# A change to a kernel

A Trainium2 kernel in Tile. Each change is traced through the code before it is run; then its result is given, and at the end why.

## The inputs

From the reference program:

~~~python
kernel_name = 'mk_gnn_preln_d4_gnn_r16_eb39a3'
~~~

The reference program's inputs, by name, type and shape:

~~~text
x: float32 [3125, 64]
src: int32 [100000]
dst: int32 [100000]
edge_attr_32: float32 [100000, 32]
edge_attr_64: float32 [100000, 64]
edge_attr_9: float32 [100000, 9]
edge_type_65: int32 [100000]
L0_gnn_Wq0: float32 [64, 64]
L0_gnn_bq0: float32 [64]
L0_gnn_Wk0: float32 [64, 64]
L0_gnn_bk0: float32 [64]
L0_gnn_Wv0: float32 [64, 64]
L0_gnn_bv0: float32 [64]
L0_gnn_We0: float32 [32, 64]
L0_gnn_Ws0: float32 [64, 64]
L0_gnn_bs0: float32 [64]
L0_gnn_Wq1: float32 [64, 64]
L0_gnn_bq1: float32 [64]
L0_gnn_Wk1: float32 [64, 64]
L0_gnn_bk1: float32 [64]
L0_gnn_Wv1: float32 [64, 64]
L0_gnn_bv1: float32 [64]
L0_gnn_We1: float32 [32, 64]
L0_gnn_Ws1: float32 [64, 64]
L0_gnn_bs1: float32 [64]
L0_gnn_Wq2: float32 [64, 64]
L0_gnn_bq2: float32 [64]
L0_gnn_Wk2: float32 [64, 64]
L0_gnn_bk2: float32 [64]
L0_gnn_Wv2: float32 [64, 64]
L0_gnn_bv2: float32 [64]
L0_gnn_We2: float32 [32, 64]
L0_gnn_Ws2: float32 [64, 64]
L0_gnn_bs2: float32 [64]
L0_gnn_prelu_a: float32 []
L1_gnn_Wq: float32 [64, 128]
L1_gnn_Cqk: float32 [64, 9, 128]
L1_gnn_Cv: float32 [64, 9, 128]
L1_gnn_k_w1: float32 [64, 64]
L1_gnn_k_b1: float32 [64]
L1_gnn_k_w2: float32 [64, 128]
L1_gnn_k_b2: float32 [128]
L1_gnn_v_w1: float32 [64, 64]
L1_gnn_v_b1: float32 [64]
L1_gnn_v_w2: float32 [64, 128]
L1_gnn_v_b2: float32 [128]
L1_gnn_W_out: float32 [128, 64]
L1_gnn_W_self: float32 [64, 64]
L1_gnn_gamma: float32 [64]
L1_gnn_beta: float32 [64]
L2_gnn_w1_l: float32 [64, 64]
L2_gnn_b1: float32 [64]
L2_gnn_w1_r: float32 [64, 64]
L2_gnn_w2_l: float32 [64, 64]
L2_gnn_b2: float32 [64]
L2_gnn_w2_r: float32 [64, 64]
L3_gnn_W: float32 [2, 65, 64, 64]
L3_gnn_root: float32 [2, 64, 64]
L3_gnn_bias: float32 [2, 64]
L3_gnn_res_W: float32 [2, 64, 64]
L3_gnn_res_b: float32 [2, 64]
~~~

## The kernel

This version passes the check below. Parts that the changes do not touch are left out, as marked.

~~~python
import math
from contextlib import ExitStack
import concourse.bass as bass
import concourse.tile as tile
from concourse import mybir
from concourse._compat import with_exitstack
F32 = mybir.dt.float32
BF16 = mybir.dt.bfloat16
I32 = mybir.dt.int32
AF = mybir.ActivationFunctionType
ALU = mybir.AluOpType
AX = mybir.AxisListType
PSUM = bass.MemoryType.PSUM
DRAM = bass.MemoryType.DRAM
P = 128
N = 3125
NP = 125
NT = 25
D = 64
E = 100000
NS = 784
EP = P * NS
G = 16
NG = NS // G
GE = P * G
LASTP = (E - (NG - 1) * GE) // G
LO = 64
HI = 49
QROWS = LO * HI
QX = 128
# ... lines 31 to 36 stand in the diff
def gnn_stack(ctx: ExitStack, tc: tile.TileContext, a: dict, out: bass.AP):
    nc = tc.nc
    V, S, PE, GP = nc.vector, nc.scalar, nc.tensor, nc.gpsimd
    const = ctx.enter_context(tc.tile_pool(name="const", bufs=1))
    node = ctx.enter_context(tc.tile_pool(name="node", bufs=1))
    wts = ctx.enter_context(tc.tile_pool(name="wts", bufs=2))
    dram = ctx.enter_context(tc.tile_pool(name="dram", bufs=1, space=DRAM))
    dcum = ctx.enter_context(tc.tile_pool(name="dcum", bufs=2, space=DRAM))
    def dma(dst, src):
        return nc.sync.dma_start(dst, src)
    def gather(dst, table, idx):
        return GP.indirect_dma_start(
            out=dst, out_offset=None, in_=table,
            in_offset=bass.IndirectOffsetOnAxis(ap=idx, axis=0),
        )
    def bcast_rows(ap, parts):
        n = ap.shape[-1]
        return bass.AP(tensor=ap.tensor, offset=ap.offset, ap=[[0, parts], [1, n]])
    def slots(table, g):
        return table.rearrange("(p j) f -> p j f", p=P)[:, g * G:(g + 1) * G, :]
    diff = const.tile([P, P], I32, name="diff")
    GP.iota(diff, pattern=[[1, P]], base=0, channel_multiplier=-1)
    ident = const.tile([P, P], F32, name="ident")
    V.tensor_scalar(ident, diff, 0.0, None, op0=ALU.is_equal)
    before = const.tile([P, P], F32, name="before")
# ... lines 62 to 67 stand in the diff
    dsti = const.tile([P, NS], I32, name="dsti")
    msgi = const.tile([P, NS], I32, name="msgi")
    wrel = const.tile([P, NS], F32, name="wrel")
    typf = const.tile([P, NS], F32, name="typf")
    same = const.tile([P, NS], F32, name="same")
    reset = const.tile([P, NS], F32, name="reset")
    prevm = const.tile([P, P], F32, name="prevm")
    prevt = const.tile([P, P], F32, name="prevt")
    prevneg = const.tile([P, P], F32, name="prevneg")
    begi = const.tile([NP, NT], I32, name="begi")
    endi = const.tile([NP, NT], I32, name="endi")
    cari = const.tile([NP, NT], I32, name="cari")
    rcnt = const.tile([NP, NT], F32, name="rcnt")
    tab = dram.tile([EP, ROW], F32, name="tab")
# ... lines 82 to 87 stand in the diff
        zeros = kp.tile([P, G, QX], F32, name="zeros")
# ... lines 89 to 96 stand in the diff
        V.tensor_copy(iof, iot)
        keys = {}
        for name, pad in (("dst", N), ("src", 0), ("edge_type_65", 0)):
            t = kp.tile([P, NG, G], I32, name=f"k_{name}")
            V.memset(t[:, NG - 1, :], pad)
            flat = a[name]
            full = flat[0:(NG - 1) * GE].rearrange("(g p j) -> p g j", p=P, j=G)
            for g0 in range(0, NG - 1, 16):
                dma(t[:, g0:g0 + 16, :], full[:, g0:g0 + 16, :])
# ... lines 106 to 108 left out
        dsf = kp.tile([P, NG, G], F32, name="dsf")
        digi = kp.tile([P, NG, G], I32, name="digi")
        lo = kp.tile([P, NG, G], F32, name="lo")
        hi = kp.tile([P, NG, G], F32, name="hi")
        for g0, g1 in ((0, 16), (16, 32), (32, NG)):
            sl = slice(g0, g1)
# ... lines 115 to 126 left out
        ph = pp.tile([HI, LO], F32, name="ph", tag="ph")
# ... lines 128 to 142 left out
        V.tensor_scalar(hexc, hexc, hoff, None, op0=ALU.add)
# ... lines 144 to 146 left out
        base = hexc
        for g in range(NG):
            last = g == NG - 1
            np_, ne = (LASTP, LASTP * G) if last else (P, GE)
            rows = rp.tile([P, G, ROW], F32, name="rows", tag="rows")
# ... lines 152 to 157 left out
            for name, c0, w in (("edge_attr_32", C32, DE), ("edge_attr_64", C64, DF), ("edge_attr_9", C9, DS)):
                src = a[name]
# ... lines 160 to 167 left out
            for j in range(G):
                for s0, s1 in ((0, G // 2), (G // 2, G)):
                    s0 = max(s0, j)
# ... lines 171 to 176 left out
            pt = pp.tile([HI, G, P], BF16, name="pt", tag="pt")
# ... lines 178 to 182 left out
            pb = pp.tile([P, G, LO], F32, name="pb", tag="pb")
            for j in range(G):
                PE.matmul(pb[:, j, :], lhsT=oht[:, j, :], rhs=free[:, j - 1, :] if j else base, start=True, stop=True)
            sel = wp.tile([P, G, LO], F32, name="sel", tag="sel")
# ... lines 187 to 196 left out
            base = free[:, G - 1, :]
# ... lines 198 to 204 left out
    with tc.tile_pool(name="fkey", bufs=1) as kp, tc.tile_pool(name="fwork", bufs=2) as wp, tc.tile_pool(
        name="fps", bufs=1, space=PSUM
    ) as pp:
# ... lines 208 to 214 left out
        V.scalar_tensor_tensor(msgi, srcf, float(R), typf, op0=ALU.mult, op1=ALU.add)
# ... lines 216 to 219 left out
        ps = pp.tile([P, 2, P], F32, name="pfl", tag="pfl")
# ... lines 221 to 229 left out
        for t, src in ((off, offt), (num, cntt)):
            dma(t, src.rearrange("h l -> (h l)")[0:N].rearrange("(p t) -> p t", t=NT))
        V.tensor_scalar(rcnt, num, 1.0, None, op0=ALU.max)
# ... lines 233 to 235 left out
        GP.iota(qi, pattern=[[1, NT]], base=EP, channel_multiplier=NT)
        V.tensor_copy(quo, qi)
        V.tensor_scalar(has, num, 0.0, None, op0=ALU.is_gt)
# ... lines 239 to 245 left out
        V.tensor_scalar(endf, endf, float(EP), None, op0=ALU.add)
# ... lines 247 to 251 left out
        V.tensor_scalar(tmp, rem, 0.0, None, op0=ALU.is_lt)
        V.tensor_sub(quo, quo, tmp)
        V.tensor_scalar(tmp, rem, float(NS), None, op0=ALU.is_ge)
        V.tensor_add(quo, quo, tmp)
        V.tensor_scalar(tmp, quo, float(NS), None, op0=ALU.mult)
        V.tensor_tensor(tmp, off, tmp, op=ALU.is_lt)
        V.scalar_tensor_tensor(quo, quo, float(-P), tmp, op0=ALU.add, op1=ALU.mult)
        V.tensor_scalar(quo, quo, float(P), None, op0=ALU.add)
# ... lines 260 to 264 left out
    def nodes(ap):
        return ap.rearrange("(p t) d -> p t d", t=NT)
    def store_nodes(dst, src):
        for p0, p1 in ((0, 112), (112, NP)):
            dma(dst[p0:p1], src[p0:p1])
    def layernorm_relu():
        with tc.tile_pool(name="ln", bufs=1) as lp:
            st = lp.tile([NP, 3, NT], F32, name="lnst")
            cen = lp.tile([NP, NT, D], F32, name="lncen")
            sq = lp.tile([NP, NT, D], F32, name="lnsq")
            V.tensor_reduce(st[:, 0, :], x, axis=AX.X, op=ALU.add)
            V.tensor_scalar(st[:, 0, :], st[:, 0, :], 1.0 / D, None, op0=ALU.mult)
            V.tensor_sub(cen, x, st[:, 0, :].unsqueeze(2).to_broadcast([NP, NT, D]))
            S.activation(sq, cen, AF.Square)
            V.tensor_reduce(st[:, 1, :], sq, axis=AX.X, op=ALU.add)
            S.activation(st[:, 2, :], st[:, 1, :], AF.Sqrt, bias=eps, scale=1.0 / D)
# ... lines 281 to 293 stand in the diff
        return t
    def spread_queries(pool, qt, qq, group):
        zq = pool.tile([QROWS - N, QX], F32, name="zq")
        V.memset(zq, 0.0)
        dma(qt[N:QROWS, :], zq)
        store_nodes(nodes(qt[0:N, :]), qq)
        for t in range(NT):
            st = GP.indirect_dma_start(
                out=qx[:], out_offset=bass.IndirectOffsetOnAxis(ap=begi[:, t:t + 1], axis=0),
# ... lines 303 to 306 left out
    def load_queries(qg, qt, g):
        if g:
            dma(qg, slots(qx[0:EP, :], g)[:, :, :])
        else:
            gather(qg[:, 0, :], qt[:], dsti[:, 0:1])
            dma(qg[:, 1:, :], slots(qx[0:EP, :], g)[:, 1:, :])
    def fill_queries(qg, prev, g):
        for j in range(G):
            if prev is not None:
                V.scalar_tensor_tensor(qg[:, j, :], prev, same[:, g * G + j:g * G + j + 1], qg[:, j, :],
                                       op0=ALU.mult, op1=ALU.add)
# ... lines 318 to 329 left out
    def edge_softmax(H, VW, group, name):
# ... lines 331 to 335 left out
        with tc.tile_pool(name="sm", bufs=3) as sp:
# ... lines 337 to 341 left out
            for g in range(NG):
# ... lines 343 to 349 left out
                for i in range(H):
                    V.tensor_tensor_scan(mt[:, i, 1:], rs, alpha[:, :, i], mt[:, i, 0:1], op0=ALU.add, op1=ALU.max)
                dw = sp.tile([P, 2, H, G], F32, name="dw")
                V.tensor_add(dw[:, 0], mt[:, :, :G], rs.unsqueeze(1).to_broadcast([P, H, G]))
                V.tensor_sub(dw[:, 0], dw[:, 0], mt[:, :, 1:])
                V.tensor_sub(dw[:, 1], alpha.rearrange("p g h -> p h g"), mt[:, :, 1:])
                S.activation(dw, dw, AF.Exp)
# ... lines 357 to 359 left out
                S.copy(data[:, :, :, VW], w)
                S.copy(data[:, :, :, SW], mt[:, :, 1:].rearrange("p h g -> p g h"))
                for j in range(G):
                    if prev is not None:
                        if H <= 2:
                            for i in range(H):
                                V.scalar_tensor_tensor(data[:, j, i, :SW], prev[:, i, :SW], dw[:, 0, i, j:j + 1],
                                                       data[:, j, i, :SW], op0=ALU.mult, op1=ALU.add)
                        else:
                            t = sp.tile([P, H, SW], F32, name="dec")
                            V.tensor_mul(t, prev[:, :, :SW], dw[:, 0, :, j:j + 1].to_broadcast([P, H, SW]))
                            V.tensor_add(data[:, j, :, :SW], data[:, j, :, :SW], t)
                    prev = data[:, j]
                mprev = mt
                dma(slots(cum[0:EP, :], g), data.rearrange("p g h w -> p g (h w)"))
            V.tensor_copy(tail, prev)
# ... lines 376 to 382 stand in the diff
                PE.matmul(pm, lhsT=tail[:, i, SW:W].to_broadcast([P, P]), rhs=ident, start=True, stop=True)
                am = cp.tile([P, P], F32, name="am")
                V.tensor_add(am, pm, prevneg)
                V.tensor_reduce(cr[:, i, SW:W], am, axis=AX.X, op=ALU.max)
                V.tensor_scalar(am, am, cr[:, i, SW:W], None, op0=ALU.subtract)
                S.activation(am, am, AF.Exp)
                V.tensor_mul(am, am, prevt)
                pt = pp.tile([P, P], F32, name="pt")
                PE.transpose(pt, am, ident)
                at = cp.tile([P, P], F32, name="at")
                V.tensor_copy(at, pt)
                pv = pp.tile([P, SW], F32, name="pv")
                PE.matmul(pv, lhsT=at, rhs=tail[:, i, :SW], start=True, stop=True)
                V.tensor_copy(cr[:, i, :SW], pv)
            dma(car[0:P, :], cr.rearrange("p h w -> p (h w)"))
    def merged(pool, cum, car, H, VW):
# ... lines 399 to 407 left out
        S.activation(mm, mm, AF.Exp)
        for i, t in enumerate((e, c)):
            for k in range(H):
                V.tensor_mul(t[:, :, k, :SW], t[:, :, k, :SW],
                             mm[:, i, :, k:k + 1].to_broadcast([NP, NT, SW]))
        V.tensor_add(e[:, :, :, :SW], e[:, :, :, :SW], c[:, :, :, :SW])
        V.tensor_scalar(mx, e[:, :, :, VW], 1e-16, None, op0=ALU.add)
        V.reciprocal(mx, mx)
        o = pool.tile([NP, NT, H, VW], F32, name="osm")
# ... lines 417 to 423 stand in the diff
            zr = sp.tile([1, D], F32, name="zr", bufs=1)
            V.memset(zr, 0.0)
# ... lines 426 to 431 stand in the diff
                if weight is not None:
                    V.tensor_mul(m, m, weight[:, g * G:(g + 1) * G].unsqueeze(2).to_broadcast([P, G, D]))
                for j in range(G):
                    if prev is not None:
                        V.scalar_tensor_tensor(m[:, j, :], prev, same[:, g * G + j:g * G + j + 1], m[:, j, :],
                                               op0=ALU.mult, op1=ALU.add)
                    prev = m[:, j, :]
                dma(slots(cum[0:EP, :], g), m)
            pv = pp.tile([P, D], F32, name="pv")
            PE.matmul(pv, lhsT=prevm, rhs=prev, start=True, stop=True)
            cr = sp.tile([P, D], F32, name="cr", bufs=1)
            V.tensor_copy(cr, pv)
            dma(car[0:P, :], cr)
        e, c = end_rows(pool, cum, car, D)
        V.tensor_add(e, e, c)
        return e
    dma(x, nodes(a["x"]))
# ... lines 449 to 455 stand in the diff
        qt = dram.tile([QROWS, QX], F32, name=f"qt{l}")
        skip = wts.tile([NP, NT, D], F32, name="skip", tag="skip")
        wed = wts.tile([H * DE, D], F32, name="wed", tag="wed")
        V.memset(wed, 0.0)
        for i in range(H):
            dma(wed[i * DE:(i + 1) * DE, i * C:(i + 1) * C], w["We"][:, i * C:(i + 1) * C])
        with tc.tile_pool(name="tn", bufs=1) as tp, tc.tile_pool(name="tnp", bufs=2, space=PSUM) as pp:
            wa = tp.tile([D + 1, 3 * D + QW], F32, name="wa")
            qc = 2 * D
            for nm, c0 in (("k", 0), ("v", D), ("q", qc), ("s", qc + QW)):
                dma(wa[:D, c0:c0 + D], w[f"W{nm}"])
                dma(wa[D:D + 1, c0:c0 + D], w[f"b{nm}"].rearrange("(o d) -> o d", o=1))
            we = tp.tile([DE, D], F32, name="we")
            dma(we, w["We"])
            pe = pp.tile([D, DE], F32, name="pwt", tag="pwt", bufs=1)
            PE.transpose(pe, we, ident[:DE, :DE])
            web = tp.tile([D, H * DE], F32, name="web")
            V.memset(web, 0.0)
            for i in range(H):
                V.tensor_copy(web[i * C:(i + 1) * C, i * DE:(i + 1) * DE], pe[i * C:(i + 1) * C, :])
            pq = pp.tile([D, D + 1], F32, name="pq", tag="pwt", bufs=1)
            PE.transpose(pq, wa[:, qc:qc + D], ident[:D + 1, :D + 1])
            wqt = tp.tile([D, D + 1], F32, name="wqt")
            V.tensor_copy(wqt, pq)
# ... lines 480 to 486 stand in the diff
                V.memset(qq[:, :, QW:], 0.0)
            for t in range(NT):
                ps = pp.tile([NP, 3 * D + QW], F32, name="pn", tag="pn")
                PE.matmul(ps, lhsT=hT[:, t, :], rhs=wa, start=True, stop=True)
                V.tensor_copy(kv[:, t, :], ps[:, :qc])
                S.mul(qq[:, t, :QW], ps[:, qc:qc + QW], 1.0 / math.sqrt(C))
                V.tensor_copy(skip[:, t, :], ps[:, qc + QW:])
            store_nodes(nodes(kvt[:]), kv)
            spread_queries(tp, qt, qq, f"q{l}")
# ... lines 496 to 501 stand in the diff
                dma(ea, slots(tab, g)[:, :, C32:C32 + DE])
                load_queries(qg, qt, g)
                for j in range(G):
                    s = g * G + j
                    gather(kvg[:, j, :], kvt[:], srci[:, s:s + 1])
                prevq[0] = fill_queries(qg, prevq[0], g)
                prod = ep.tile([P, G, H, C + DE], F32, name="prod", bufs=2)
                eab = ea.unsqueeze(2).to_broadcast([P, G, H, DE])
                V.tensor_mul(prod[:, :, :, :C], qg[:, :, :D].rearrange("p g (h c) -> p g h c", h=H),
                             kvg[:, :, :D].rearrange("p g (h c) -> p g h c", h=H))
                V.tensor_mul(prod[:, :, :, C:], qg[:, :, D:QW].rearrange("p g (h c) -> p g h c", h=H), eab)
                alpha = ep.tile([P, G, H], F32, name="alpha", bufs=2)
                V.tensor_reduce(alpha, prod, axis=AX.X, op=ALU.add)
                def fill(data, wgt):
                    V.tensor_mul(data[:, :, :, :C], kvg[:, :, D:].rearrange("p g (h c) -> p g h c", h=H),
                                 wgt.unsqueeze(3).to_broadcast([P, G, H, C]))
                    V.tensor_mul(data[:, :, :, C:C + DE], eab, wgt.unsqueeze(3).to_broadcast([P, G, H, DE]))
                return alpha, fill
            cum, car, tail = edge_softmax(H, C + DE, group, f"t{l}")
        carries(car, tail, H, C + DE)
        with tc.tile_pool(name="tf", bufs=1) as fp, tc.tile_pool(name="tfp", bufs=2, space=PSUM) as pp:
            o = merged(fp, cum, car, H, C + DE)
            oe = fp.tile([NP, NT, H * DE], F32, name="oe")
            S.copy(oe.rearrange("p t (h c) -> p t h c", h=H), o[:, :, :, C:])
            oT = transposed(fp, pp, oe, H * DE, "oT")
            V.tensor_add(skip.rearrange("p t (h c) -> p t h c", h=H), skip.rearrange("p t (h c) -> p t h c", h=H),
                         o[:, :, :, :C])
            for t0 in range(0, NT, 5):
                ps = pp.tile([NP, 5, D], F32, name="pn", tag="pn")
                for i in range(5):
                    PE.matmul(ps[:, i, :], lhsT=oT[:, t0 + i, :], rhs=wed, start=True, stop=True)
                V.tensor_add(h[:, t0:t0 + 5, :], skip[:, t0:t0 + 5, :], ps)
            if l < 2:
                neg = fp.tile([NP, NT, D], F32, name="neg")
                V.tensor_scalar(neg, h, 0.0, slope, op0=ALU.min, op1=ALU.mult)
# ... lines 537 to 545 stand in the diff
        first, last = dstf[:, 0:1], dstf[:, NS - 1:NS]
        isf = kp.tile([P, NS], F32, name="isf", tag="rfwd")
        V.tensor_scalar(isf, dstf, first, None, op0=ALU.is_equal)
        isl = kp.tile([P, NS], F32, name="isl", tag="rbwd")
        V.tensor_scalar(isl, dstf, last, None, op0=ALU.is_equal)
        ends = kp.tile([P, 2, R], F32, name="ends")
        yield
        for r in range(R):
            for i, m in enumerate((isl, isf)):
                t = wp.tile([P, NS], F32, name="fscr", tag="rmask")
                V.scalar_tensor_tensor(t, typf, float(r), m, op0=ALU.is_equal, op1=ALU.mult,
                                       accum_out=ends[:, i, r:r + 1])
            if r % 3 == 2:
                yield
        pc = pp.tile([P, 2, R], F32, name="pc", tag="pe")
        PE.matmul(pc[:, 0, :], lhsT=prevm, rhs=ends[:, 0, :], start=True, stop=True)
        PE.matmul(pc[:, 1, :], lhsT=prevt, rhs=ends[:, 1, :], start=True, stop=True)
        cin = kp.tile([P, 2, R], F32, name="cin")
        V.tensor_copy(cin, pc)
        link = kp.tile([P, NS + 1], F32, name="link")
        V.memset(link[:, 0:1], 1.0)
        V.tensor_copy(link[:, 1:NS], same[:, 1:])
        V.memset(link[:, NS:], 1.0)
        fs, bs = link[:, :NS], link[:, 1:]
        cnt = wrel
        V.memset(cnt, 2.0)
        yield
        for r in range(R):
            m = wp.tile([P, NS], F32, name="rmask", tag="rmask")
            V.tensor_scalar(m, typf, float(r), None, op0=ALU.is_equal)
            f = wp.tile([P, NS], F32, name="rfwd", tag="rfwd")
            V.tensor_tensor_scan(f, fs, m, cin[:, 0, r:r + 1], op0=ALU.mult, op1=ALU.add)
            b = wp.tile([P, NS], F32, name="rbwd", tag="rbwd")
            V.tensor_tensor_scan(b[:, ::-1], bs[:, ::-1], m[:, ::-1], cin[:, 1, r:r + 1], op0=ALU.mult, op1=ALU.add)
            V.tensor_add(f, f, b)
            V.copy_predicated(cnt, m.bitcast(I32), f)
            yield
# ... lines 583 to 599 stand in the diff
                ps = pp.tile([NP, OV + D], F32, name="pn", tag="pn")
                PE.matmul(ps, lhsT=hT[:, t, :], rhs=wa, start=True, stop=True)
                S.copy(qq[:, t, :], ps[:, :OV])
# ... lines 603 to 684 stand in the diff
                def fill(data, wgt):
                    V.tensor_mul(data[:, :, :, :DQ], kvg[:, :, OV:].rearrange("p g (h c) -> p g h c", h=H),
# ... lines 687 to 694 stand in the diff
            dma(wo, w["W_out"])
            o = merged(fp, cum, car, H, DQ)
            oT = transposed(fp, pp, o.rearrange("p t h c -> p t (h c)"), OV, "oT")
            for t0 in range(0, NT, 5):
                ps = pp.tile([NP, 5, D], F32, name="pn", tag="pn")
                for i in range(5):
                    PE.matmul(ps[:, i, :], lhsT=oT[:, t0 + i, :], rhs=wo, start=True, stop=True)
                V.tensor_add(own[:, t0:t0 + 5, :], own[:, t0:t0 + 5, :], ps)
            part = fp.tile([NP, 2, D], F32, name="part")
            stat = fp.tile([NP, 2, D], F32, name="stat")
            gb = fp.tile([NP, 2, D], F32, name="gb")
            dma(gb[:, 0, :], bcast_rows(w["gamma"], NP))
            dma(gb[:, 1, :], bcast_rows(w["beta"], NP))
            sq = fp.tile([NP, NT, D], F32, name="sq")
            for i, t in enumerate((own, sq)):
                if i:
                    S.activation(sq, own, AF.Square)
                V.tensor_reduce(part[:, i, :], t.rearrange("p t d -> p d t"), axis=AX.X, op=ALU.add)
                ps = pp.tile([NP, D], F32, name="pst", tag="pst", bufs=1)
                PE.matmul(ps, lhsT=ones[:NP, :NP], rhs=part[:, i, :], start=True, stop=True)
                if not i:
                    S.mul(stat[:, 0, :], ps, 1.0 / N)
                    V.tensor_sub(own, own, stat[:, 0, :].unsqueeze(1).to_broadcast([NP, NT, D]))
                else:
                    S.activation(stat[:, 1, :], ps, AF.Sqrt, bias=eps, scale=1.0 / N)
            V.reciprocal(stat[:, 1, :], stat[:, 1, :])
            V.tensor_mul(stat[:, 1, :], stat[:, 1, :], gb[:, 0, :])
            V.tensor_mul(own, own, stat[:, 1, :].unsqueeze(1).to_broadcast([NP, NT, D]))
            V.tensor_add(own, own, gb[:, 1, :].unsqueeze(1).to_broadcast([NP, NT, D]))
# ... lines 724 to 730 stand in the diff
            wl = fp.tile([2 * D, D], F32, name="wl")
            bb = fp.tile([NP, D], F32, name="bb")
# ... lines 733 to 739 stand in the diff
            mT = transposed(fp, pp, mh, 2 * D, "mT")
            for t0 in range(0, NT, 5):
                ps = pp.tile([NP, 5, D], F32, name="pn", tag="pn")
                for i in range(5):
                    PE.matmul(ps[:, i, :], lhsT=mT[:, t0 + i, :], rhs=wl, start=True, stop=True)
                V.tensor_add(h[:, t0:t0 + 5, :], ps, bb.unsqueeze(1).to_broadcast([NP, 5, D]))
            if l == 1:
                V.tensor_scalar(h, h, 0.0, None, op0=ALU.max)
# ... lines 748 to 755 stand in the diff
            own = fp.tile([NP, NT, D], F32, name="own")
            res = fp.tile([NP, NT, D], F32, name="res")
            with tc.tile_pool(name="rw", bufs=1) as rp:
                wr = rp.tile([D, R, D], F32, name="wr")
                dma(wr, a["L3_gnn_W"][l].rearrange("r d k -> d r k"))
                wo = rp.tile([D, 2 * D], F32, name="wo")
                dma(wo[:, :D], a["L3_gnn_root"][l])
                dma(wo[:, D:], a["L3_gnn_res_W"][l])
                bb = rp.tile([NP, 2 * D], F32, name="bb")
                dma(bb[:, :D], bcast_rows(a["L3_gnn_bias"][l], NP))
                dma(bb[:, D:], bcast_rows(a["L3_gnn_res_b"][l], NP))
                hT = transposed(rp, pp, h, D, "hT")
                for t in range(NT):
                    ps = pp.tile([NP, 2 * D], F32, name="po", tag="pn")
                    PE.matmul(ps, lhsT=hT[:, t, :], rhs=wo, start=True, stop=True)
                    V.tensor_add(own[:, t, :], ps[:, :D], bb[:, :D])
                    V.tensor_add(res[:, t, :], ps[:, D:], bb[:, D:])
                    xs = rp.tile([NP, R * D], F32, name="xs", bufs=3)
                    for k, r0 in enumerate(range(0, R, 8)):
                        n = min(8, R - r0) * D
                        pm = pp.tile([NP, 8 * D], F32, name="pm", bufs=3)
                        PE.matmul(pm[:, :n], lhsT=hT[:, t, :], rhs=wr[:, r0:r0 + n // D, :].rearrange("d r k -> d (r k)"),
                                  start=True, stop=True)
                        if k % 2:
                            S.copy(xs[:, r0 * D:r0 * D + n], pm[:, :n])
# ... lines 781 to 784 left out
            agg = edge_sum(fp, xw.rearrange("n (r k) -> (n r) k", r=R), msgi, f"r{l}", weight=wrel)
# ... lines 786 to 818 left out
~~~

## The check

Each version is built for the chip and then run in the instruction-level simulator with its race detector on. The run must end, and the outputs must be finite and agree with the reference within bounds. A version can fail by a data race, a semaphore race, a deadlock, NaN or inf, wrong values, a read of memory that it has not written, or a refusal by the build. The simulator fills memory that was never written with NaN and refuses most reads of bytes that still belong to an earlier tile. Tile gives a tile its slot at its first write; tiles of one tag take their slots in the order in which the code first writes them, while other ready work may be reordered; a deadlock over slots is found when the kernel is built.

## Change 1, to the kernel above

~~~diff
--- before.py
+++ after.py
@@ -31,6 +31,7 @@
 DE, DS, DF = 32, 9, 64
 C32, C64, C9, CK = 0, 32, 96, 105
 ROW = 108
+OV = 128
 R = 65
 BIG = 1.0e30
 @with_exitstack
@@ -62,6 +63,8 @@
     V.tensor_scalar(before, diff, 0.0, None, op0=ALU.is_gt)
     after = const.tile([P, P], F32, name="after")
     V.tensor_scalar(after, diff, 0.0, None, op0=ALU.is_lt)
+    identb = const.tile([P, P], BF16, name="identb")
+    V.tensor_copy(identb, ident)
     ones = const.tile([P, P], F32, name="ones")
     V.memset(ones, 1.0)
     srci = const.tile([P, NS], I32, name="srci")
@@ -82,6 +85,8 @@
     qx = dram.tile([EP + N, QX], F32, name="qx")
     offt = dram.tile([HI, LO], F32, name="offt")
     cntt = dram.tile([HI, LO], F32, name="cntt")
+    wt = dram.tile([EP, 2 * OV], F32, name="wt")
+    sht = dram.tile([NS, 3 * DS, P], BF16, name="sht")
     with tc.tile_pool(name="skey", bufs=1) as kp, tc.tile_pool(name="swork", bufs=2) as wp, tc.tile_pool(
         name="srow", bufs=3
     ) as rp, tc.tile_pool(name="sps", bufs=1, space=PSUM) as pp:
@@ -89,8 +94,6 @@
         V.memset(zeros, 0.0)
         onesr = kp.tile([P, LO], F32, name="onesr")
         V.memset(onesr, 1.0)
-        identb = kp.tile([P, P], BF16, name="identb")
-        V.tensor_copy(identb, ident)
         iot = kp.tile([P, LO], I32, name="iot")
         GP.iota(iot, pattern=[[1, LO]], base=0, channel_multiplier=0)
         iof = kp.tile([P, LO], F32, name="iof")
@@ -281,13 +284,13 @@
             V.reciprocal(st[:, 2, :], st[:, 2, :])
             V.tensor_mul(cen, cen, st[:, 2, :].unsqueeze(2).to_broadcast([NP, NT, D]))
             V.tensor_scalar(h, cen, 0.0, None, op0=ALU.max)
-    def transposed(pool, pp, src, w, name, rows=None):
+    def transposed(pool, pp, src, w, name, rows=None, bufs=None):
         t = pool.tile([rows or w, NT, NP], F32, name=name)
         if rows:
             V.memset(t[w:rows], 1.0)
         for t0 in range(0, NT, 4):
             n = min(4, NT - t0)
-            ps = pp.tile([P, 4, P], F32, name="ptr", tag="ptr")
+            ps = pp.tile([P, 4, P], F32, name="ptr", tag="ptr", bufs=bufs)
             for i in range(n):
                 PE.transpose(ps[:w, i, :NP], src[:, t0 + i, :], ident[:NP, :NP])
             S.copy(t[:w, t0:t0 + n, :], ps[:w, :n, :NP])
@@ -376,7 +379,7 @@
         return cum, car, tail
     def carries(car, tail, H, VW):
         W, SW = VW + 2, VW + 1
-        with tc.tile_pool(name="cr", bufs=2) as cp, tc.tile_pool(name="crp", bufs=2, space=PSUM) as pp:
+        with tc.tile_pool(name="cr", bufs=2) as cp, tc.tile_pool(name="crp", bufs=1, space=PSUM) as pp:
             cr = cp.tile([P, H, W], F32, name="cr", bufs=1)
             for i in range(H):
                 pm = pp.tile([P, P], F32, name="pm")
@@ -417,7 +420,7 @@
         for k in range(H):
             V.tensor_mul(o[:, :, k, :], e[:, :, k, :VW], mx[:, :, k:k + 1].to_broadcast([NP, NT, VW]))
         return o
-    def edge_sum(pool, table, idx, name, weight=None):
+    def edge_sum(pool, table, idx, name, weight=None, beside=iter(())):
         cum = dcum.tile([EP + 1, D], F32, name=f"cum_{name}", tag="cum")
         car = dram.tile([P + 1, D], F32, name=f"car_{name}")
         with tc.tile_pool(name="es", bufs=3) as sp, tc.tile_pool(name="esp", bufs=1, space=PSUM) as pp:
@@ -426,6 +429,7 @@
             zero_row(cum, car, zr)
             prev = None
             for g in range(NG):
+                next(beside, None)
                 m = sp.tile([P, G, D], F32, name="msg", bufs=4)
                 for j in range(G):
                     gather(m[:, j, :], table, idx[:, g * G + j:g * G + j + 1])
@@ -449,7 +453,80 @@
     layernorm_relu()
     slope = node.tile([NP, 1], F32, name="slope")
     dma(slope, bcast_rows(a["L0_gnn_prelu_a"], NP))
-    def transformer(l, H, C):
+    def edge_weights(cp, ep, pp):
+        w1 = cp.tile([P, P], F32, name="w1")
+        b1 = cp.tile([P, 1], F32, name="b1")
+        w2 = cp.tile([P, OV], F32, name="w2")
+        b2 = cp.tile([3, 2, OV], F32, name="b2")
+        for i, nm in enumerate(("k", "v")):
+            for k in range(2):
+                dma(w1[k * D:(k + 1) * D, i * D:(i + 1) * D], a[f"L1_gnn_{nm}_w1"])
+            dma(b1[i * D:(i + 1) * D, :], a[f"L1_gnn_{nm}_b1"].rearrange("(d o) -> d o", o=1))
+            dma(w2[i * D:(i + 1) * D, :], a[f"L1_gnn_{nm}_w2"])
+            dma(b2[:, i, :], bcast_rows(a[f"L1_gnn_{nm}_b2"], 3))
+        parts = [cp.tile([3, 2, OV], BF16, name=f"b2p{k}") for k in range(3)]
+        acc = cp.tile([3, 2, OV], F32, name="b2acc")
+        for k, t in enumerate(parts):
+            V.tensor_copy(t, b2)
+            if k < 2:
+                V.tensor_sub(b2, b2, t)
+        V.tensor_scalar(acc, parts[0], ident[:3, 0:1], None, op0=ALU.mult)
+        for k in (1, 2):
+            V.scalar_tensor_tensor(acc, parts[k], ident[:3, k:k + 1], acc, op0=ALU.mult, op1=ALU.add)
+        b2r = cp.tile([3, 2, OV], BF16, name="b2r")
+        V.tensor_copy(b2r, acc)
+        one3 = cp.tile([3, P], BF16, name="one3")
+        V.memset(one3, 1.0)
+        rows = sht.rearrange("t k p -> (t k) p")
+        for s0 in range(0, NS, 8):
+            ef = ep.tile([P, 8, DF + DS], F32, name="ef")
+            dma(ef, tab.rearrange("(p j) f -> p j f", p=P)[:, s0:s0 + 8, C64:C64 + DF + DS])
+            pe = pp.tile([P, 4, P], F32, name="pe", tag="pe", bufs=2)
+            for i in range(4):
+                e2 = ep.tile([P, 2, DF], F32, name="e2")
+                S.copy(e2, ef[:, 2 * i:2 * i + 2, :DF])
+                PE.transpose(pe[:, i, :], e2.rearrange("p a f -> p (a f)"), ident)
+            eT = ep.tile([P, 4, P], F32, name="eT")
+            S.copy(eT, pe)
+            hid = ep.tile([P, 2, 4, P], F32, name="hid")
+            for k in range(2):
+                ph = pp.tile([P, 4, P], F32, name="ph", tag="pe", bufs=2)
+                PE.matmul(ph, lhsT=w1[k * D:(k + 1) * D, :], rhs=eT[k * D:(k + 1) * D], start=True, stop=True)
+                S.activation(hid[:, k], ph, AF.Relu, bias=b1)
+            yield
+            sh = ef[:, :, DF:]
+            s3 = ep.tile([P, 8, 3, DS], BF16, name="s3")
+            rest = ep.tile([P, 2, 8, DS], F32, name="srest")
+            S.copy(s3[:, :, 0, :], sh)
+            V.tensor_sub(rest[:, 0], sh, s3[:, :, 0, :])
+            S.copy(s3[:, :, 1, :], rest[:, 0])
+            V.tensor_sub(rest[:, 1], rest[:, 0], s3[:, :, 1, :])
+            S.copy(s3[:, :, 2, :], rest[:, 1])
+            pst = pp.tile([4 * 3 * DS, 2, P], BF16, name="pst", tag="pe", bufs=2)
+            for q in range(2):
+                PE.transpose(pst[:, q, :], s3[:, 4 * q:4 * q + 4].rearrange("p j k s -> p (j k s)"), identb)
+            sT = ep.tile([4 * 3 * DS, 2, P], BF16, name="sT")
+            S.copy(sT, pst)
+            for q in range(2):
+                t0 = (s0 + 4 * q) * 3 * DS
+                dma(rows[t0:t0 + 4 * 3 * DS, :], sT[:, q, :])
+            wo = ep.tile([P, 8, 2 * OV], F32, name="wo")
+            for i0 in (0, 2):
+                pw = [pp.tile([P, 2, 2, OV], F32, name=f"pw{m}") for m in range(2)]
+                for m in range(2):
+                    PE.matmul(pw[m], lhsT=one3, rhs=b2r[:, m, :].unsqueeze(1).to_broadcast([3, 4, OV]),
+                              start=True, stop=False)
+                for i in range(2):
+                    for k in range(2):
+                        for m in range(2):
+                            r = slice(m * D, (m + 1) * D)
+                            PE.matmul(pw[m][:, i, k, :], lhsT=hid[r, k, i0 + i, :], rhs=w2[r, :], start=False,
+                                      stop=(i == 1 and k == 1))
+                for m in range(2):
+                    S.copy(wo[:, 2 * i0:2 * i0 + 4, m * OV:(m + 1) * OV], pw[m].rearrange("p i k o -> p (i k) o"))
+            dma(wt.rearrange("(p j) f -> p j f", p=P)[:, s0:s0 + 8, :], wo)
+            yield
+    def transformer(l, H, C, weights):
         w = {k: a[f"L0_gnn_{k}{l}"] for k in ("Wq", "bq", "Wk", "bk", "Wv", "bv", "We", "Ws", "bs")}
         QW = D + H * DE
         kvt = dram.tile([N, 2 * D], F32, name=f"kvt{l}")
@@ -480,7 +557,7 @@
             pw = pp.tile([D + 1, H * DE], F32, name="pw", tag="pwt", bufs=1)
             PE.matmul(pw, lhsT=wqt, rhs=web, start=True, stop=True)
             V.tensor_copy(wa[:, qc + D:qc + QW], pw)
-            hT = transposed(tp, pp, h, D, "hT", D + 1)
+            hT = transposed(tp, pp, h, D, "hT", D + 1, bufs=1)
             kv = tp.tile([NP, NT, 2 * D], F32, name="kv")
             qq = tp.tile([NP, NT, QX], F32, name="qq")
             if QW < QX:
@@ -496,6 +573,8 @@
         with tc.tile_pool(name="te", bufs=3) as ep:
             prevq = [None]
             def group(g):
+                for _ in range(1 if g % 3 else 2):
+                    next(weights, None)
                 kvg = ep.tile([P, G, 2 * D], F32, name="kvg")
                 qg = ep.tile([P, G, QX], F32, name="qg")
                 ea = ep.tile([P, G, DE], F32, name="ea")
@@ -537,9 +616,15 @@
                 V.scalar_tensor_tensor(h, h, 0.0, neg, op0=ALU.max, op1=ALU.add)
             else:
                 V.tensor_add(x, x, h)
-    transformer(0, 2, 32)
-    transformer(1, 2, 32)
-    transformer(2, 1, 64)
+    with tc.tile_pool(name="ewc", bufs=1) as ewc, tc.tile_pool(name="ew", bufs=2) as ew, tc.tile_pool(
+        name="ewp", bufs=1, space=PSUM
+    ) as ewp:
+        weights = edge_weights(ewc, ew, ewp)
+        transformer(0, 2, 32, weights)
+        transformer(1, 2, 32, weights)
+        transformer(2, 1, 64, weights)
+        for _ in weights:
+            pass
     def relation_counts(kp, wp, pp):
         dstf = kp.tile([P, NS], F32, name="rdst", tag="rmask")
         V.tensor_copy(dstf, dsti)
@@ -583,17 +668,17 @@
         V.tensor_scalar(cnt, cnt, -1.0, None, op0=ALU.add)
         V.reciprocal(cnt, cnt)
     def tensor_field():
-        H, DQ, OV = 8, 16, 128
-        w = {k: a[f"L1_gnn_{k}"] for k in ("Wq", "Cqk", "Cv", "k_w1", "k_b1", "k_w2", "k_b2", "v_w1", "v_b1", "v_w2",
-                                           "v_b2", "W_out", "W_self", "gamma", "beta")}
+        H, DQ = 8, 16
+        w = {k: a[f"L1_gnn_{k}"] for k in ("Wq", "Cqk", "Cv", "W_out", "W_self", "gamma", "beta")}
         qt = dram.tile([QROWS, QX], F32, name="qtf")
-        xt = dram.tile([N, D], F32, name="xtf")
+        xt = dram.tile([N, 2 * D], F32, name="xtf")
         own = wts.tile([NP, NT, D], F32, name="own", tag="skip")
         with tc.tile_pool(name="fn", bufs=1) as tp, tc.tile_pool(name="fnp", bufs=2, space=PSUM) as pp:
             wa = tp.tile([D, OV + D], F32, name="wa")
             dma(wa[:, :OV], w["Wq"])
             dma(wa[:, OV:], w["W_self"])
-            dma(nodes(xt[:]), h)
+            for i in range(2):
+                dma(nodes(xt[:])[:, :, i * D:(i + 1) * D], h)
             hT = transposed(tp, pp, h, D, "hT")
             qq = tp.tile([NP, NT, OV], F32, name="qq")
             for t in range(NT):
@@ -603,82 +688,67 @@
                 V.tensor_copy(own[:, t, :], ps[:, OV:])
             spread_queries(tp, qt, qq, "qf")
         with tc.tile_pool(name="fw", bufs=1) as cp, tc.tile_pool(name="fe", bufs=2) as ep, tc.tile_pool(
-            name="fpz", bufs=2, space=PSUM
-        ) as pz, tc.tile_pool(name="fp1", bufs=1, space=PSUM) as p1:
-            cc = cp.tile([P, 4, 2 * OV], F32, name="cc")
-            ch = cp.tile([D, 2 * OV], F32, name="ch")
+            name="fps", bufs=2, space=PSUM
+        ) as pp:
+            cc = cp.tile([P, 5, 2 * OV], F32, name="cc")
             for i, nm in enumerate(("Cqk", "Cv")):
                 o = slice(i * OV, (i + 1) * OV)
                 for k in range(2):
-                    dma(cc[k * D:(k + 1) * D, :, o], w[nm].rearrange("d s o -> d s o")[:, k:8:2, :])
-                dma(ch[:, o], w[nm][:, 8, :])
-            w1 = cp.tile([P, P], F32, name="w1")
-            b1 = cp.tile([P, 1], F32, name="b1")
-            w2 = cp.tile([P, 2 * OV], F32, name="w2")
-            V.memset(w2, 0.0)
-            b2 = cp.tile([P, 2 * OV], F32, name="b2")
-            for i, nm in enumerate(("k", "v")):
-                for k in range(2):
-                    dma(w1[k * D:(k + 1) * D, i * D:(i + 1) * D], w[f"{nm}_w1"])
-                dma(b1[i * D:(i + 1) * D, :], w[f"{nm}_b1"].rearrange("(d o) -> d o", o=1))
-                dma(w2[i * D:(i + 1) * D, i * OV:(i + 1) * OV], w[f"{nm}_w2"])
-                dma(b2[:, i * OV:(i + 1) * OV], bcast_rows(w[f"{nm}_b2"], P))
+                    dma(cc[k * D:(k + 1) * D, :4, o], w[nm].rearrange("d s o -> d s o")[:, k:8:2, :])
+                    dma(cc[k * D:(k + 1) * D, 4, o], w[nm][:, 8, :])
+            K3 = 3 * DS
+            want = cp.tile([K3, 5, 2, D], I32, name="want")
+            GP.iota(want, pattern=[[2, 5], [1, 2], [0, D]], base=0, channel_multiplier=0)
+            V.memset(want[:, 4], DS - 1)
+            wantf = cp.tile([K3, 5, 2, D], F32, name="wantf")
+            V.tensor_copy(wantf, want)
+            ki = cp.tile([K3, 1], I32, name="ki")
+            GP.iota(ki, pattern=[[0, 1]], base=0, channel_multiplier=1)
+            kf = cp.tile([K3, 3], F32, name="kf")
+            V.tensor_copy(kf[:, 0:1], ki)
+            for i in range(2):
+                V.tensor_scalar(kf[:, i + 1:i + 2], kf[:, i:i + 1], float(DS), float(-DS), op0=ALU.is_ge, op1=ALU.mult)
+                V.tensor_add(kf[:, i + 1:i + 2], kf[:, i + 1:i + 2], kf[:, i:i + 1])
+            sel = cp.tile([K3, 5, 2 * D], BF16, name="sel")
+            V.tensor_scalar(sel, wantf.rearrange("k c h d -> k c (h d)"), kf[:, 2:3], None, op0=ALU.is_equal)
             prevq = [None]
-            counting = relation_counts(cp, cp, p1)
             def group(g):
-                for _ in range(2):
-                    next(counting, None)
-                xg = ep.tile([P, G, D], F32, name="xg")
+                xg = ep.tile([P, G, 2 * D], F32, name="xg")
                 qg = ep.tile([P, G, OV], F32, name="qg")
-                ef = ep.tile([P, G, DF + DS], F32, name="ef")
-                dma(ef, slots(tab, g)[:, :, C64:C64 + DF + DS])
+                kvg = ep.tile([P, G, 2 * OV], F32, name="kvg")
+                sh = ep.tile([K3, G, P], BF16, name="sh")
+                dma(sh, sht[g * G:(g + 1) * G].rearrange("t k p -> k t p"))
+                dma(kvg, slots(wt, g))
                 load_queries(qg, qt, g)
                 for j in range(G):
                     s = g * G + j
                     gather(xg[:, j, :], xt[:], srci[:, s:s + 1])
                 prevq[0] = fill_queries(qg, prevq[0], g)
-                kvg = ep.tile([P, G, 2 * OV], F32, name="kvg")
-                for b in range(2):
-                    pe = p1.tile([P, 4, P], F32, name="pe")
+                for j0 in range(0, G, 4):
+                    px = pp.tile([P, 4, P], F32, name="px")
                     for i in range(4):
-                        e2 = ep.tile([P, 2, DF], F32, name="e2")
-                        S.copy(e2, ef[:, b * 8 + 2 * i:b * 8 + 2 * i + 2, :DF])
-                        PE.transpose(pe[:, i, :], e2.rearrange("p a f -> p (a f)"), ident)
-                    eT = ep.tile([P, 4, P], F32, name="eT")
-                    S.copy(eT, pe)
-                    hid = ep.tile([P, 2, 4, P], F32, name="hid")
-                    for k in range(2):
-                        ph = p1.tile([P, 4, P], F32, name="ph")
-                        PE.matmul(ph, lhsT=w1[k * D:(k + 1) * D, :], rhs=eT[k * D:(k + 1) * D], start=True, stop=True)
-                        S.activation(hid[:, k], ph, AF.Relu, bias=b1)
-                    for q in range(2):
-                        j0 = b * 8 + q * 4
-                        z = ep.tile([P, 4, DS, D], F32, name="z")
-                        V.tensor_mul(z, xg[:, j0:j0 + 4, :].unsqueeze(2).to_broadcast([P, 4, DS, D]),
-                                     ef[:, j0:j0 + 4, DF:].unsqueeze(3).to_broadcast([P, 4, DS, D]))
-                        pzh = p1.tile([D, 4, P], F32, name="pzh")
-                        for i in range(4):
-                            PE.transpose(pzh[:, i, :], z[:, i, 8, :], ident)
-                        zh = ep.tile([D, 4, P], F32, name="zh")
-                        S.copy(zh, pzh)
-                        for i2 in range(2):
-                            pa = pz.tile([P, 2, 2 * OV], F32, name="pa", bufs=2)
-                            pw = pz.tile([P, 2, 2 * OV], F32, name="pw", bufs=1)
-                            for i1 in range(2):
-                                i = 2 * i2 + i1
-                                pt = pz.tile([P, 4, P], F32, name="pt", bufs=2)
-                                for c in range(4):
-                                    PE.transpose(pt[:, c, :], z[:, i, 2 * c:2 * c + 2, :].rearrange("p s d -> p (s d)"),
-                                                 ident)
-                                zT = ep.tile([P, 4, P], F32, name="zT")
-                                S.copy(zT, pt)
-                                for c in range(4):
-                                    PE.matmul(pa[:, i1, :], lhsT=zT[:, c, :], rhs=cc[:, c, :], start=(c == 0), stop=False)
-                                PE.matmul(pa[:, i1, :], lhsT=zh[:, i, :], rhs=ch, start=False, stop=True)
-                                PE.matmul(pw[:, i1, :], lhsT=hid[:, i1, q * 2 + i2, :], rhs=w2, start=True, stop=True)
-                            we = ep.tile([P, 2, 2 * OV], F32, name="we")
-                            V.tensor_add(we, pw, b2.unsqueeze(1).to_broadcast([P, 2, 2 * OV]))
-                            V.tensor_mul(kvg[:, j0 + 2 * i2:j0 + 2 * i2 + 2, :], we, pa)
+                        PE.transpose(px[:, i, :], xg[:, j0 + i, :], ident)
+                    xT = ep.tile([P, 4, P], F32, name="xT")
+                    S.copy(xT, px)
+                    zT = []
+                    for c in range(5):
+                        pb = pp.tile([P, 4, P], F32, name="pb", bufs=3)
+                        PE.matmul(pb, lhsT=sel[:, c, :], rhs=sh[:, j0:j0 + 4, :], start=True, stop=True)
+                        z = ep.tile([P, 4, P], F32, name="zT", bufs=8)
+                        V.tensor_mul(z, xT, pb)
+                        zT.append(z)
+                    pa = [pp.tile([P, 2, 2 * OV], F32, name="pa", bufs=3) for _ in range(2)]
+                    for i in range(4):
+                        for c in range(4):
+                            PE.matmul(pa[i // 2][:, i % 2, :], lhsT=zT[c][:, i, :], rhs=cc[:, c, :],
+                                      start=(c == 0 and i % 2 == 0), stop=False)
+                    for i in (0, 2, 1, 3):
+                        k = slice(i // 2 * D, (i // 2 + 1) * D)
+                        PE.matmul(pa[i // 2][:, i % 2, :], lhsT=zT[4][k, i, :], rhs=cc[k, 4, :], start=False,
+                                  stop=bool(i % 2))
+                    for i2 in range(2):
+                        kv = kvg[:, j0 + 2 * i2:j0 + 2 * i2 + 2, :]
+                        V.tensor_mul(kv, kv, pa[i2])
                 V.tensor_mul(kvg[:, :, :OV], qg, kvg[:, :, :OV])
                 alpha = ep.tile([P, G, H], F32, name="alpha")
                 V.tensor_reduce(alpha, kvg[:, :, :OV].rearrange("p g (h c) -> p g h c", h=H), axis=AX.X, op=ALU.add)
@@ -687,8 +757,6 @@
                                  wgt.unsqueeze(3).to_broadcast([P, G, H, DQ]))
                 return alpha, fill
             cum, car, tail = edge_softmax(H, DQ, group, "tf")
-            for _ in counting:
-                pass
         carries(car, tail, H, DQ)
         with tc.tile_pool(name="ff", bufs=1) as fp, tc.tile_pool(name="ffp", bufs=2, space=PSUM) as pp:
             wo = fp.tile([OV, D], F32, name="wo")
@@ -724,7 +792,7 @@
             V.tensor_add(x, x, own)
     layernorm_relu()
     tensor_field()
-    def sage(l):
+    def sage(l, beside):
         ht = dram.tile([N, D], F32, name=f"ht{l}")
         dma(nodes(ht[:]), h)
         with tc.tile_pool(name="sg", bufs=1) as fp, tc.tile_pool(name="sgp", bufs=2, space=PSUM) as pp:
@@ -733,7 +801,7 @@
             dma(wl[:D, :], a[f"L2_gnn_w{l}_l"])
             dma(wl[D:, :], a[f"L2_gnn_w{l}_r"])
             dma(bb, bcast_rows(a[f"L2_gnn_b{l}"], NP))
-            agg = edge_sum(fp, ht[:], srci, f"s{l}")
+            agg = edge_sum(fp, ht[:], srci, f"s{l}", beside=beside)
             mh = fp.tile([NP, NT, 2 * D], F32, name="mh")
             V.tensor_mul(mh[:, :, :D], agg, rcnt.unsqueeze(2).to_broadcast([NP, NT, D]))
             S.copy(mh[:, :, D:], h)
@@ -748,8 +816,12 @@
             else:
                 V.tensor_add(x, x, h)
     layernorm_relu()
-    sage(1)
-    sage(2)
+    with tc.tile_pool(name="rc", bufs=1) as rc, tc.tile_pool(name="rcp", bufs=1, space=PSUM) as rcp:
+        counting = relation_counts(rc, rc, rcp)
+        sage(1, counting)
+        sage(2, counting)
+        for _ in counting:
+            pass
     def rgcn(l):
         xw = dram.tile([N, R * D], F32, name=f"xw{l}")
         with tc.tile_pool(name="rg", bufs=1) as fp, tc.tile_pool(name="rgp", bufs=2, space=PSUM) as pp:
~~~

### Trace

1. Hunks in order.
- `OV = 128` becomes global; `identb` moves to `const`.
- New DRAM tiles: `wt` [100352, 256] f32, `sht` [784, 27, 128] bf16.
- `transposed` gains `bufs`; `crp` drops to `bufs=1`; `edge_sum` steps a generator `beside`.
- New generator `edge_weights`: pools `ewc`, `ew`, `ewp`; PSUM tags `pe` (2), `pw0`, `pw1`.
- `transformer`: `ptr` at `bufs=1`; `group` steps `weights`.
- `tensor_field`: `xt` doubled to 128 columns, `cc` has 5 chunks, new `sel`, `sh`; PSUM `px`, `pb`, `pa`.
- `relation_counts` moves beside `sage`, pools `rc`, `rcp`.

2. Do the PSUM banks fit in 8? `pw0`, `pw1` are 2·2·128 fp32 = 2048 B, one bank each; with `pe` ×2, `ewp` holds 4.
- With `tnp`: `pwt` 1 + `ptr` 1 + `pn` 2 (320 fp32) = 4, total 8.
- With `crp`: `pm`, `pt`, `pv` = 3, total 7.
- With `tfp`: `ptr` 2 + `pn` 2, total 8.
- `fps`: `px` 2 + `pb` 3 + `pa` 3 = 8, after `ewp` has closed.
- `sage`: `rcp` 1 + `sgp` 4 + `esp` 1 = 6.
The head of `edge_softmax` is left out; the old `tensor_field` held 8 banks around it (5 in `fpz`, 3 in `fp1`), so it takes none.

3. SBUF in the transformer edge phase, bytes per partition. `ew`: `ef` 2336, `e2` 512, `eT` 2048, `hid` 4096, `s3` 432, `srest` 576, `sT` 512, `wo` 8192 = 18704, ×2 = 37408. `ewc` about 5400. `const` about 26800, `node` 12900, `wts` 14464. `te`: 49152 + 6144 + 16384 + 256 = 71936. Sum about 168900. The `data` allocation is left out; at 8448 ×3, with the other tiles of `sm`, the total is about 196100, some 16 KiB under about 212800. In `tensor_field`, `fe` is 38912 ×2 + `zT` 16384 + `alpha` 1024, and the [P, NS] tiles of the counts are gone.

4. Generator counts. 784/8 = 98 trips, two yields each: 196. Each layer steps 49 + 17 (g = 0, 3, …, 48) = 66; three layers give 198, and `for _ in weights` drains any rest before `tensor_field` reads `wt` and `sht`. `relation_counts` yields 1 + 21 + 1 + 65 = 88 times against 98 steps in two `sage` calls; `wrel` is read by `edge_sum(..., weight=wrel)` in `rgcn`, defined after the drain.

5. Can slots lock? Tag `pe`, 2 slots, order `pe`, `ph`(0), `ph`(1), `pst`. `ph`(1) needs the slot of `pe`, freed by `S.copy(eT, pe)`, which depends on neither `ph`. `pst` needs the slot of `ph`(0), freed by its Relu. `pw0`/`pw1` at `i0 = 2` follow the copies of `i0 = 0`. `zT` holds 5 live of 8, `pa` 2 of 3, `pb` frees after each `tensor_mul`. In `rc`, `dstf` (tag `rmask`) has its last readers in `isf` and `isl`, issued before the first `fscr`. No cycle forms.

6. Slot mapping of the weights. `pe[:, i]` holds slot 2i on partitions 0–63 and 2i+1 on 64–127. `hid[r, k, i]` is the hidden layer of net m for slot 2i+k. `pw[m][:, i, k]` uses `hid[r, k, i0 + i]`, slot 2·i0 + 2i + k, and lands in `wo[:, 2*i0 + (2i+k), m*OV:]`. For `i0 = 2, i = 1, k = 1`: slot 7, `wo[:, 7]`. Last trip `s0 = 776` covers 776–783. `slots(wt, g)` uses the same `(p j)` split, so every byte read was written.

7. Bias. `parts` are three bf16 terms of `b2`; `ident[:3, k:k+1]` puts term k on partition k; `one3` sums the three. `start=True` writes the whole bank and sets its bits, and the four `start=False` matmuls add. The result is hid·w2 + b2, as the old `we`.

8. Do two row tiles meet in one bank? The Trainium skill, page "PSUM — Partial Sum Buffer", states that writes from different row tiles of one tiling mode into one bank collide. The 64-row matmuls alternate `pw[0]` (rows 0–63) and `pw[1]` (rows 64–127), separate tiles and banks. `pw[1]` also takes the bias matmul from rows 0–2. That one has 3 rows against 64, and the `pw[0]` matmul on rows 0–63, which overlap its rows, is issued between them. The skill's page "TensorE: Matmul & The Clock Gate" gives matmuls start and end in program order, and weight loads overlap only where the row groups differ. The rows 64–127 write therefore starts behind one that had to follow the bias matmul. In `tensor_field`, `k = i // 2` gives `pa[0]` rows 0–63 and `pa[1]` rows 64–127, after full 128-row matmuls.

9. `sht` layout. `s3[:, 4q:4q+4]` flattens to (j k s) = 108 columns; the bf16 transpose writes 128 elements, even count, at byte 0 or 256. Row `t0 = (s0 + 4q)·27`; last: 780·27 = 21060, +108 = 21168 = 784·27. The reload `t k p -> k t p` puts term·9 + s on the partition. `ef` columns 32–104 are those the old code read, with `sh` at 96–104.

10. Selector. `want` = 2c + h, chunk 4 overwritten with 8. `kf`: 26 → 17 → 8, 9 → 0 → 0, 8 → 8 → 8, that is k mod 9. `pb[(h d), j, p]` sums the three terms of harmonic 2c + h in fp32. `xT` holds x twice, `cc[k*D + d, c]` holds `C[d, 2c+k]`, and both halves of `cc[:, 4]` hold `C[d, 8]`; only one half is used per `i`, so harmonic 8 counts once. Both column halves of `xt` are written before the gather.

11. Written-bits of `pa`. `i = 0, c = 0` starts and clears the bank; `i = 1, c = 0` finds columns 256–511 clear and overwrites, then adds. No second start falls in that bank before `(0, 2, 1, 3)` completes the sums. `kv *= pa` multiplies the loaded weights, equal to the old `we * pa`.

12. Operand legality. `tensor_mul(z, xT, pb)` and `tensor_mul(kv, kv, pa[i2])` take one PSUM input each. GpSimd's new `iota` calls write only `want` and `ki` in SBUF. `lhsT` and `rhs` start on the same partition in every new matmul, both bf16 or both fp32, with fp32 output of at most 512 columns. No new DMA casts: `sT`, `sht`, `sh` are all bf16.

13. Weighing. No fault is certain from the printed lines. The riskiest new access is the write to `pw[1]` from rows 0–2 followed by rows 64–127; it is closed by the intervening `PE.matmul(pw[m][:, i, k, :], lhsT=hid[r, k, i0 + i, :], ...)` with `m = 0` and the separate tiles per `m`. A bank-conflict report there ranks first among possible failures, a refusal over space or the broadcast `rhs` second. The version is expected to pass.

Verdict before the run: it passes the check (chance of passing: 66 in 100).

### Result

The version passed the check. It also gave the right result on a Trainium2 chip.

## Why change 1 passed

A near version failed with a data race:

~~~text
PsumBankConflict: PSUM bank conflict (core 0): PE WRITE(pw_9570) and the earlier PE WRITE(pw_9570) both use PSUM bank 2, partitions 0-31, and nothing orders them: the earlier instruction is PE instruction #6328 and engine PE is only synchronized with PE instructions through #6318. PSUM collision: two Tensor Engine matmuls from different row tiles (stationary operands at SBUF partitions 0 and 64, tiling mode 64x128) write the same PSUM bank quadrant (partitions 0-127 and 0-127) without ordering. The PE array runs different row tiles of one tiling mode concurrently; on trn2 this is NRT error 1004 (PSUM_COLLISION) at 4 or more fp32 columns per matmul and silently wrong sums at 1-2 columns.
[cut]
~~~

From that version to this one (the hunks that bear on the fault; 7 others are left out):

~~~diff
--- before.py
+++ after.py
@@ -512,12 +512,17 @@
                 dma(rows[t0:t0 + 4 * 3 * DS, :], sT[:, q, :])
             wo = ep.tile([P, 8, 2 * OV], F32, name="wo")
-            for i in range(4):
-                pw = pp.tile([P, 2, 2, OV], F32, name="pw")
-                for k in range(2):
-                    PE.matmul(pw[:, k], lhsT=one3, rhs=b2r, start=True, stop=False)
-                    for m in range(2):
-                        PE.matmul(pw[:, k, m, :], lhsT=hid[m * D:(m + 1) * D, k, i, :], rhs=w2[m * D:(m + 1) * D, :],
-                                  start=False, stop=(m == 1))
-                S.copy(wo[:, 2 * i:2 * i + 2, :], pw.rearrange("p k m o -> p k (m o)"))
+            for i0 in (0, 2):
+                pw = [pp.tile([P, 2, 2, OV], F32, name=f"pw{m}") for m in range(2)]
+                for m in range(2):
+                    PE.matmul(pw[m], lhsT=one3, rhs=b2r[:, m, :].unsqueeze(1).to_broadcast([3, 4, OV]),
+                              start=True, stop=False)
+                for i in range(2):
+                    for k in range(2):
+                        for m in range(2):
+                            r = slice(m * D, (m + 1) * D)
+                            PE.matmul(pw[m][:, i, k, :], lhsT=hid[r, k, i0 + i, :], rhs=w2[r, :], start=False,
+                                      stop=(i == 1 and k == 1))
+                for m in range(2):
+                    S.copy(wo[:, 2 * i0:2 * i0 + 4, m * OV:(m + 1) * OV], pw[m].rearrange("p i k o -> p (i k) o"))
             dma(wt.rearrange("(p j) f -> p j f", p=P)[:, s0:s0 + 8, :], wo)
             yield
~~~

The easiest place to break is the second layer of `edge_weights`, where nets k and v contract over rows 0–63 and rows 64–127 of `hid`. The Trainium skill, page "PSUM — Partial Sum Buffer", gives the rule: two TensorE writes from different row tiles of one tiling mode into one bank and quadrant collide.

The near version had one tile, `pw = pp.tile([P, 2, 2, OV], F32, name="pw")`, of 2·2·128·4 = 2048 bytes, one bank. Under `for m in range(2)` it wrote `pw[:, k, 0, :]` from `hid[0:64]`, then at once `pw[:, k, 1, :]` from `hid[64:128]`. The message matches: both writes go to `pw_9570`, bank 2, stationary operands at partitions 0 and 64, tiling mode 64x128. Disjoint columns of the bank do not help.

The passing line is `pw = [pp.tile([P, 2, 2, OV], F32, name=f"pw{m}") for m in range(2)]`. With `r = slice(m * D, (m + 1) * D)`, each tile takes 64-row matmuls from one row tile only. The bias matmul into `pw[1]` has 3 rows from partition 0 and is likely not of the 64x128 mode; it passed the check and ran right on the chip.

The trace in hindsight. Step 8 decided it: `pw[0]` and `pw[1]` are separate banks, each written by one 64-row tile only.

Step 13 ranked the 3-row bias write into `pw[1]` riskiest. The near version shows that the hazard met was the pair of 64-row tiles in one bank. The pass settles the bias doubt, the space doubt and the broadcast `rhs`.

Step 2 inferred the PSUM use of `edge_softmax` from the old kernel, and step 3 assumed the size of `data`; both lines are left out. The closing of the bias doubt in step 8 inferred, from program order and overlapping rows, that one write follows another; the message shows that program order alone does not order row tiles of one mode.

To carry over. When a change adds matmuls whose `lhsT` slices start at partitions 0 and 64 with the same row count, list the PSUM bank each one writes, and check that each row tile has a bank of its own or that something orders the two writes; different columns of one bank are not enough.
